# A change to a kernel

A Trainium2 kernel in Tile. Each change is traced through the code before it is run; then its result is given, and at the end why.

## The inputs

From the reference program:

~~~python
kernel_name = 'mk_decoder_postln_d2_seqx_r8_086ed8'
~~~

The reference program's inputs, by name, type and shape:

~~~text
x: float32 [32, 56, 128]
ctx_1024: float32 [32, 1500, 128]
L0_attn_wq: float32 [128, 128]
L0_attn_bq: float32 [128]
L0_attn_wk: float32 [128, 128]
L0_attn_bk: float32 [128]
L0_attn_wv: float32 [128, 128]
L0_attn_bv: float32 [128]
L0_attn_wo: float32 [128, 128]
L0_attn_bo: float32 [128]
L0_xattn_Wk: float32 [128, 128]
L0_xattn_Wv: float32 [128, 128]
L0_xattn_bv: float32 [128]
L0_xattn_Wq: float32 [128, 128]
L0_xattn_bq: float32 [128]
L0_xattn_Wo: float32 [128, 128]
L0_xattn_bo: float32 [128]
L0_ffn_w_up: float32 [8, 512, 128]
L0_ffn_w_down: float32 [8, 128, 512]
L0_ffn_b_up: float32 [8, 512]
L0_ffn_b_down: float32 [8, 128]
L0_ffn_w_router: float32 [8, 128]
L1_attn_ln_g: float32 [128]
L1_attn_ln_b: float32 [128]
L1_attn_mix_w: float32 [128, 1, 3]
L1_attn_mix_b: float32 [128]
L1_attn_Wi: float32 [128, 128]
L1_attn_bi: float32 [128]
L1_attn_Wsin: float32 [128, 32]
L1_attn_bsin: float32 [32]
L1_attn_Wd: float32 [128, 32]
L1_attn_bd: float32 [32]
L1_attn_Wsel: float32 [128, 32]
L1_attn_bsel: float32 [32]
L1_attn_Wso: float32 [32, 128]
L1_attn_bso: float32 [128]
L1_attn_Wg: float32 [128, 128]
L1_attn_bg: float32 [128]
L1_attn_Wout: float32 [128, 128]
L1_attn_bout: float32 [128]
L1_xattn_ln_gamma: float32 [128]
L1_xattn_ln_beta: float32 [128]
L1_xattn_w_q: float32 [128, 1024]
L1_xattn_w_kv: float32 [128, 2048]
L1_xattn_w_out: float32 [1024, 128]
L1_xattn_b_out: float32 [128]
L1_xattn_gate: float32 [1]
L1_ffn_shared_gate: float32 [256, 128]
L1_ffn_shared_up: float32 [256, 128]
L1_ffn_shared_down: float32 [128, 256]
L1_ffn_gate_w: float32 [8, 128, 256]
L1_ffn_up_w: float32 [8, 128, 256]
L1_ffn_down_w: float32 [8, 256, 128]
L1_ffn_router_w: float32 [8, 128]
L1_ffn_routing_bias: float32 [8]
~~~

## The kernel

This version passes the check below.

~~~python
import math
from contextlib import ExitStack
import concourse.bass as bass
import concourse.tile as tile
from concourse import mybir
from concourse.masks import make_identity
from concourse._compat import with_exitstack
F32 = mybir.dt.float32
AF = mybir.ActivationFunctionType
ALU = mybir.AluOpType
AX = mybir.AxisListType
B, S, D, SK = 32, 56, 128, 1500
G = 4
NG = B // G
T = G * S
NJ = G // 2
TP = 2 * S
H0, DH0, WIN = 16, 8, 32
H1, DH1 = 16, 64
E = 8
U0, U1 = 512, 256
SD = 32
PK, CK = 125, 12
NS, CS = 3, 4
EPS = 1e-5
NEG = -1.0e30
SQ = [
    "wq0", "wk0", "wv0", "wo0", "xq0", "xk0", "xv0", "xo0", "wi1", "wg1", "wout1",
]
C_SIN = len(SQ) * D
C_DEC = C_SIN + SD
C_SEL = C_DEC + SD
C_R0 = C_SEL + SD
C_R1 = C_R0 + E
N_SQ = C_R1 + E
VEC = [
    "bq0", "bk0", "bv0", "xbq0", "xbv0", "lng1", "lnb1", "mixb1", "mw0", "mw1", "mw2",
    "bi1", "bg1", "bso1", "xg1", "xb1",
]
C_BUP = len(VEC)
N_VEC = C_BUP + E * U0 // D
SVEC = ["bsin1", "bdec1", "bsel1"]
ROW = ["bo0", "xbo0", "bout1", "xbo1"]
C_RB = len(ROW) * D
C_GATE = C_RB + E
N_ROW = C_GATE + 1
@with_exitstack
def decoder_kernel(
    ctx: ExitStack,
    tc: tile.TileContext,
    x: bass.AP,
    mem: bass.AP,
    sq_w: bass.AP,
    vecs: bass.AP,
    svecs: bass.AP,
    rows: bass.AP,
    wup0: bass.AP,
    wdn0: bass.AP,
    bdn0: bass.AP,
    wso1: bass.AP,
    heads1: bass.AP,
    shared1: bass.AP,
    gate1: bass.AP,
    up1: bass.AP,
    down1: bass.AP,
    out: bass.AP,
):
    nc = tc.nc
    PSUM = bass.MemoryType.PSUM
    P = 128
    const = ctx.enter_context(tc.tile_pool(name="const", bufs=1))
    p_sc = ctx.enter_context(tc.tile_pool(name="p_sc", bufs=4, space=PSUM))
    p_tr = ctx.enter_context(tc.tile_pool(name="p_tr", bufs=2, space=PSUM))
    p_mm = ctx.enter_context(tc.tile_pool(name="p_mm", bufs=2, space=PSUM))
    def bank(pool, tag):
        return pool.tile([P, 512], F32, tag=tag, name=tag)
    ident = const.tile([P, P], F32, name="ident")
    make_identity(nc, ident)
    vec = const.tile([P, N_VEC], F32, name="vec")
    nc.sync.dma_start(vec, vecs)
    sq = const.tile([P, N_SQ], F32, name="sq")
    for lo, hi in ((0, 4 * D), (4 * D, 8 * D), (8 * D, N_SQ)):
        nc.sync.dma_start(sq[:, lo:hi], sq_w[:, lo:hi])
    row = const.tile([P, N_ROW], F32, name="row")
    nc.sync.dma_start(row, rows.to_broadcast([P, N_ROW]))
    svec = const.tile([SD, len(SVEC)], F32, name="svec")
    nc.sync.dma_start(svec, svecs)
    wso = const.tile([SD, D], F32, name="wso")
    nc.sync.dma_start(wso, wso1)
    bdn = const.tile([E, D], F32, name="bdn")
    nc.sync.dma_start(bdn, bdn0)
    wup = const.tile([P, E * U0], F32, name="wup")
    wdn = const.tile([P, E * U0], F32, name="wdn")
    w_sh = const.tile([P, 3 * U1], F32, name="w_sh")
    w_g1 = const.tile([P, E * U1], F32, name="w_g1")
    w_u1 = const.tile([P, E * U1], F32, name="w_u1")
    w_d1 = const.tile([P, E * U1], F32, name="w_d1")
    m1 = const.tile([P, H1, D], F32, name="m1")
    n1 = const.tile([P, H1, D], F32, name="n1")
    def sqw(name):
        i = SQ.index(name)
        return sq[:, i * D : (i + 1) * D]
    def vcol(name):
        i = VEC.index(name)
        return vec[:, i : i + 1]
    def rowb(name):
        i = ROW.index(name)
        return row[:TP, i * D : (i + 1) * D]
    hmask = const.tile([P, H0], F32, name="hmask")
    nc.gpsimd.memset(hmask, 1.0)
    nc.gpsimd.affine_select(
        out=hmask, in_=hmask, compare_op=ALU.is_ge, fill=0.0, base=0,
        pattern=[[-DH0, H0]], channel_multiplier=1,
    )
    nc.gpsimd.affine_select(
        out=hmask, in_=hmask, compare_op=ALU.is_ge, fill=0.0, base=DH0 - 1,
        pattern=[[DH0, H0]], channel_multiplier=-1,
    )
    wmask = const.tile([TP, TP], F32, name="wmask")
    nc.gpsimd.memset(wmask, 0.0)
    for base, step, mult in ((WIN, -1, 1), (WIN, 1, -1)):
        nc.gpsimd.affine_select(
            out=wmask, in_=wmask, compare_op=ALU.is_ge, fill=NEG, base=base,
            pattern=[[step, TP]], channel_multiplier=mult,
        )
    nc.gpsimd.affine_select(
        out=wmask[:, :S], in_=wmask[:, :S], compare_op=ALU.is_ge, fill=NEG,
        base=S - 1, pattern=[[0, S]], channel_multiplier=-1,
    )
    nc.gpsimd.affine_select(
        out=wmask[:, S:], in_=wmask[:, S:], compare_op=ALU.is_ge, fill=NEG,
        base=-S, pattern=[[0, S]], channel_multiplier=1,
    )
    eid = const.tile([TP, NJ, E], F32, name="eid")
    nc.gpsimd.iota(
        eid, pattern=[[0, NJ], [1, E]], base=0, channel_multiplier=0,
        allow_small_or_imprecise_dtypes=True,
    )
    eid_far = const.tile([TP, NJ, E], F32, name="eid_far")
    nc.gpsimd.tensor_scalar(eid_far, eid, float(E), None, ALU.add)
    mhalf = const.tile([P, 1], F32, name="mhalf")
    nc.gpsimd.memset(mhalf, -0.5)
    tgate = const.tile([P, 1], F32, name="tgate")
    nc.scalar.activation(tgate, row[:, C_GATE : C_GATE + 1], AF.Tanh)
    gbias = const.tile([TP, D], F32, name="gbias")
    nc.gpsimd.tensor_scalar(gbias, rowb("xbo1"), tgate[:TP], None, ALU.mult)
    with tc.tile_pool(name="setup", bufs=1) as setup:
        hw = setup.tile([P, 4, H1 // 2, D], F32, name="hw")
        nc.gpsimd.dma_start(hw, heads1)
        nc.gpsimd.dma_start(wup, wup0)
        nc.gpsimd.dma_start(wdn, wdn0)
        for dst, a, b, sc in ((m1, 0, 1, DH1**-0.5), (n1, 2, 3, 1.0)):
            for q in range(2):
                for par in range(2):
                    ps = bank(p_mm, "mm")
                    r0 = par * DH1
                    for i in range(4):
                        nc.tensor.matmul(
                            ps[:, i * D : (i + 1) * D],
                            lhsT=hw[r0 : r0 + DH1, a, 4 * q + i, :],
                            rhs=hw[r0 : r0 + DH1, b, 4 * q + i, :],
                            start=True, stop=True,
                        )
                    nc.vector.tensor_scalar_mul(
                        dst[:, 8 * q + par : 8 * q + 8 : 2, :],
                        ps.rearrange("p (h d) -> p h d", h=4), sc,
                    )
    nc.gpsimd.dma_start(w_sh, shared1)
    nc.gpsimd.dma_start(w_g1, gate1)
    nc.gpsimd.dma_start(w_u1, up1)
    nc.gpsimd.dma_start(w_d1, down1)
    mempool = ctx.enter_context(tc.tile_pool(name="mem", bufs=G))
    big = ctx.enter_context(tc.tile_pool(name="big", bufs=4))
    wide = ctx.enter_context(tc.tile_pool(name="wide", bufs=7))
    tok = ctx.enter_context(tc.tile_pool(name="tok", bufs=8))
    hid = ctx.enter_context(tc.tile_pool(name="hid", bufs=2))
    one = ctx.enter_context(tc.tile_pool(name="one", bufs=1))
    two = ctx.enter_context(tc.tile_pool(name="two", bufs=2))
    tiny = ctx.enter_context(tc.tile_pool(name="tiny", bufs=4))
    def big_tile():
        return big.tile([P, H0 * TP], F32, tag="big", name="big")
    def wide_tile():
        return wide.tile([P, T], F32, tag="wide", name="wide")
    def tok_tile():
        return tok.tile([TP, D], F32, tag="tok", name="tok")
    def pair(t, j):
        return t[:, j * TP : (j + 1) * TP]
    def linear(lhsT, rhs, n, m=P, pool=p_mm, tag="mm"):
        ps = bank(pool, tag)
        nc.tensor.matmul(ps[:m, :n], lhsT=lhsT, rhs=rhs, start=True, stop=True)
        return ps[:m, :n]
    def affine(out, in_, bias, scale=1.0):
        nc.scalar.activation(out, in_, AF.Identity, bias=bias, scale=scale)
    def transposed(tiles):
        ps = bank(p_tr, "tr")
        for j, t in enumerate(tiles):
            nc.tensor.transpose(pair(ps, j), t, ident[:TP, :TP])
        return ps[:, :T]
    def to_features(tiles):
        t = wide_tile()
        nc.any.tensor_copy(t, transposed(tiles))
        return t
    def normalize(r):
        st = tiny.tile([TP, 6], F32, tag="st", name="st")
        nc.vector.bn_stats(st, r)
        mv = tiny.tile([TP, 2], F32, tag="mv", name="mv")
        nc.vector.bn_aggr(mv, st)
        rs = tiny.tile([TP, 1], F32, tag="rs", name="rs")
        nc.gpsimd.tensor_scalar(rs, mv[:, 1:2], EPS, None, ALU.add)
        nc.gpsimd.tensor_tensor(rs, rs, mhalf[:TP], ALU.pow)
        y = tok_tile()
        nc.vector.tensor_scalar(y, r, mv[:, 0:1], rs, ALU.subtract, ALU.mult)
        return y
    def plus(a, b):
        r = tok_tile()
        nc.vector.tensor_tensor(r, a, b, ALU.add)
        return r
    def ahead(a, b):
        r = tok_tile()
        nc.gpsimd.tensor_tensor(r, a, b, ALU.add)
        return r
    def self_attention(xs):
        xT = to_features(xs)
        qT, kT, oT = wide_tile(), wide_tile(), wide_tile()
        affine(qT, linear(sqw("wq0"), xT, T), vcol("bq0"))
        affine(kT, linear(sqw("wk0"), xT, T), vcol("bk0"))
        res = [ahead(t, rowb("bo0")) for t in xs]
        trs = []
        for j in range(NJ):
            v = two.tile([TP, D], F32, tag="v", name="v")
            nc.any.tensor_copy(v, linear(pair(xT, j), sqw("wv0"), D, TP))
            kb = big_tile()
            kb3 = kb.rearrange("p (h k) -> p h k", h=H0)
            nc.gpsimd.tensor_tensor(
                kb3,
                pair(kT, j).unsqueeze(1).to_broadcast([P, H0, TP]),
                hmask.unsqueeze(2).to_broadcast([P, H0, TP]),
                ALU.mult,
            )
            s = big_tile()
            s3 = s[:TP].rearrange("p (h k) -> p h k", h=H0)
            for i in range(4):
                ps = bank(p_sc, "sc")
                w = 4 * TP
                nc.tensor.matmul(
                    ps[:TP, :w], lhsT=pair(qT, j), rhs=kb[:, i * w : (i + 1) * w],
                    start=True, stop=True,
                )
                nc.vector.scalar_tensor_tensor(
                    s3[:, 4 * i : 4 * i + 4, :],
                    ps[:TP, :w].rearrange("p (h k) -> p h k", h=4),
                    DH0**-0.5,
                    wmask.unsqueeze(1).to_broadcast([TP, 4, TP]),
                    ALU.mult, ALU.add,
                )
            mx = tiny.tile([TP, H0], F32, tag="mx16", name="mx16")
            nc.vector.tensor_reduce(mx, s3, AX.X, ALU.max)
            nc.gpsimd.tensor_tensor(
                s3, s3, mx.unsqueeze(2).to_broadcast([TP, H0, TP]), ALU.subtract
            )
            nc.scalar.activation(s[:TP], s[:TP], AF.Exp)
            sm = tiny.tile([TP, H0], F32, tag="sm16", name="sm16")
            nc.vector.tensor_reduce(sm, s3, AX.X, ALU.add)
            nc.vector.reciprocal(sm, sm)
            st = big_tile()
            st3 = st[:TP].rearrange("p (h q) -> p h q", h=H0)
            for i in range(4):
                ps = bank(p_tr, "tr")
                for h in range(4):
                    nc.tensor.transpose(
                        ps[:TP, h * TP : (h + 1) * TP], s3[:, 4 * i + h, :], ident[:TP, :TP]
                    )
                nc.any.tensor_copy(st[:TP, i * 4 * TP : (i + 1) * 4 * TP], ps[:TP, : 4 * TP])
            po = bank(p_mm, "mm")
            for h in range(H0):
                c = slice(h * DH0, (h + 1) * DH0)
                nc.tensor.matmul(po[:TP, c], lhsT=st3[:, h, :], rhs=v[:, c], start=True, stop=True)
            o = two.tile([TP, D], F32, tag="o", name="o")
            nc.vector.tensor_tensor(
                o.rearrange("p (h d) -> p h d", h=H0),
                po[:TP, :D].rearrange("p (h d) -> p h d", h=H0),
                sm.unsqueeze(2).to_broadcast([TP, H0, DH0]),
                ALU.mult,
            )
            trs.append(o)
        affine(oT, transposed(trs), vcol("bv0"))
        return [
            normalize(plus(linear(pair(oT, j), sqw("wo0"), D, TP), res[j])) for j in range(NJ)
        ]
    def attend_scores(qT, n, mT):
        mx = tiny.tile([P, NS], F32, tag="mx", name="mx")
        banks = []
        w = CS * PK
        for k in range(NS):
            ps = bank(p_sc, "sc")
            nc.tensor.matmul(
                ps[:n, :w], lhsT=qT, rhs=mT[:, k * w : (k + 1) * w], start=True, stop=True
            )
            nc.vector.tensor_reduce(mx[:n, k : k + 1], ps[:n, :w], AX.X, ALU.max)
            banks.append(ps)
        nm = tiny.tile([P, 1], F32, tag="nm", name="nm")
        nc.vector.tensor_reduce(nm[:n], mx[:n], AX.X, ALU.max, negate=True)
        pr = big_tile()
        for k in range(NS):
            nc.scalar.activation(
                pr[:n, k * w : (k + 1) * w], banks[k][:n, :w], AF.Exp, bias=nm[:n]
            )
        return pr
    def attend_values(pr, n, mN):
        pt = big_tile()[:PK, : CK * P].rearrange("p (c q) -> p c q", c=CK)
        for k in range(NS):
            ps = bank(p_tr, "tr")
            ps3 = ps[:PK].rearrange("p (c q) -> p c q", c=CS)
            for c in range(CS):
                lo = (k * CS + c) * PK
                nc.tensor.transpose(ps3[:, c, :n], pr[:n, lo : lo + PK], ident[:n, :n])
            dst = pt[:, k * CS : (k + 1) * CS, :n]
            if k == 0:
                nc.scalar.copy(dst, ps3[:, :, :n])
            else:
                nc.vector.tensor_copy(dst, ps3[:, :, :n])
        po = bank(p_mm, "mm")
        for c in range(CK):
            nc.tensor.matmul(
                po[:n, : D + 1], lhsT=pt[:, c, :n], rhs=mN[:, c, :],
                start=(c == 0), stop=(c == CK - 1),
            )
        rz = tiny.tile([P, 1], F32, tag="rz", name="rz")
        nc.vector.reciprocal(rz[:n], po[:n, D : D + 1])
        o = two.tile([P, D], F32, tag="ao", name="ao")
        nc.scalar.activation(o[:n], po[:n, :D], AF.Copy, scale=rz[:n])
        return o
    def attend_out(o, n, dst):
        ps = bank(p_tr, "tr")
        nc.tensor.transpose(ps[:, :n], o[:n], ident[:n, :n])
        nc.vector.tensor_copy(dst, ps[:, :n])
    def attend_all(tiles, n):
        pr, o = {}, {}
        for t in range(len(tiles) + 2):
            if t < len(tiles):
                queries, (mT, _), _ = tiles[t]
                pr[t] = attend_scores(queries(), n, mT)
            if 0 <= t - 1 < len(tiles):
                o[t - 1] = attend_values(pr.pop(t - 1), n, tiles[t - 1][1][1])
            if 0 <= t - 2:
                attend_out(o.pop(t - 2), n, tiles[t - 2][2]())
    def load_context(b):
        mN = mempool.tile([PK, CK, D + 1], F32, tag="mN", name="mN")
        nc.gpsimd.memset(mN[:, :, D : D + 1], 1.0)
        nc.sync.dma_start(mN[:, :, :D], mem[b].rearrange("(p c) d -> p c d", p=PK))
        mT = mempool.tile([P, CK * PK], F32, tag="mT", name="mT")
        w = CS * PK
        for k in range(NS):
            ps = bank(p_tr, "tr")
            for c in range(CS):
                nc.tensor.transpose(
                    ps[:, c * PK : (c + 1) * PK], mN[:, k * CS + c, :D], ident[:PK, :PK]
                )
            nc.any.tensor_copy(mT[:, k * w : (k + 1) * w], ps[:, :w])
        return mT, mN
    def cross_attention_0(xs, mems):
        xT = to_features(xs)
        qp, qT, oT, vT = wide_tile(), wide_tile(), wide_tile(), wide_tile()
        affine(qp, linear(sqw("xq0"), xT, T), vcol("xbq0"))
        nc.scalar.mul(qT, linear(sqw("xk0"), qp, T), 1.0 / math.sqrt(D))
        res = [ahead(t, rowb("xbo0")) for t in xs]
        cols = [slice(b * S, (b + 1) * S) for b in range(G)]
        attend_all(
            [(lambda c=c: qT[:, c], m, lambda c=c: oT[:, c]) for c, m in zip(cols, mems)], S
        )
        affine(vT, linear(sqw("xv0"), oT, T), vcol("xbv0"))
        return [
            normalize(plus(linear(pair(vT, j), sqw("xo0"), D, TP), res[j])) for j in range(NJ)
        ]
    def top2(lg):
        def col(tag):
            return tiny.tile([TP, NJ], F32, tag=tag, name=tag, bufs=2)
        def all_(tag):
            return tiny.tile([TP, NJ, E], F32, tag=tag, name=tag, bufs=2)
        def wide_of(c):
            return c.unsqueeze(2).to_broadcast([TP, NJ, E])
        picks = []
        for n in range(2):
            m = col(f"m{n}")
            nc.vector.tensor_reduce(m, lg, AX.X, ALU.max)
            eq = all_("eq")
            nc.vector.tensor_tensor(eq, lg, wide_of(m), ALU.is_equal)
            nc.vector.scalar_tensor_tensor(eq, eq, -float(E), eid_far, ALU.mult, ALU.add)
            first = col("first")
            nc.vector.tensor_reduce(first, eq, AX.X, ALU.min)
            hot = all_(f"hot{n}")
            nc.vector.tensor_tensor(hot, eid, wide_of(first), ALU.is_equal)
            if n == 0:
                rest = all_("rest")
                nc.vector.scalar_tensor_tensor(rest, hot, NEG, lg, ALU.mult, ALU.add)
                lg = rest
            picks.append((m, hot))
        return picks
    def mix(picks, weights):
        w = tiny.tile([TP, NJ, E], F32, tag="wmix", name="wmix", bufs=2)
        t = tiny.tile([TP, NJ, E], F32, tag="wtmp", name="wtmp", bufs=2)
        for dst, (_, hot), p in zip((w, t), picks, weights):
            nc.vector.tensor_tensor(dst, hot, p.unsqueeze(2).to_broadcast([TP, NJ, E]), ALU.mult)
        nc.vector.tensor_tensor(w, w, t, ALU.add)
        return w
    def router(xT, c0):
        ps = bank(p_mm, "mm")
        for j in range(NJ):
            nc.tensor.matmul(
                ps[:TP, j * E : (j + 1) * E], lhsT=pair(xT, j), rhs=sq[:, c0 : c0 + E],
                start=True, stop=True,
            )
        return ps[:TP, : NJ * E].rearrange("p (j e) -> p j e", j=NJ)
    def down(hT, w, nu, j):
        ps = bank(p_mm, "mm")
        for u in range(nu):
            nc.tensor.matmul(
                ps[:TP, :D], lhsT=pair(hT[:, u, :], j), rhs=w[:, u * D : (u + 1) * D],
                start=(u == 0), stop=(u == nu - 1),
            )
        return ps[:TP, :D]
    def experts_0(xs):
        xT = to_features(xs)
        lg = tiny.tile([TP, NJ, E], F32, tag="lg", name="lg", bufs=2)
        nc.vector.tensor_copy(lg, router(xT, C_R0))
        picks = top2(lg)
        p1 = tiny.tile([TP, NJ], F32, tag="p1", name="p1", bufs=2)
        p2 = tiny.tile([TP, NJ], F32, tag="p2", name="p2", bufs=2)
        nc.vector.tensor_tensor(p2, picks[1][0], picks[0][0], ALU.subtract)
        nc.scalar.activation(p2, p2, AF.Exp)
        nc.vector.tensor_scalar_add(p1, p2, 1.0)
        nc.vector.reciprocal(p1, p1)
        nc.vector.tensor_tensor(p2, p2, p1, ALU.mult)
        w = mix(picks, (p1, p2))
        wT = two.tile([E, T], F32, tag="wT", name="wT")
        ps = bank(p_mm, "mm")
        for j in range(NJ):
            nc.tensor.matmul(
                pair(ps[:E], j), lhsT=w[:, j, :], rhs=ident[:TP, :TP], start=True, stop=True
            )
        nc.vector.tensor_copy(wT, ps[:E, :T])
        acc = [plus(linear(pair(wT, j), bdn, D, TP), xs[j]) for j in range(NJ)]
        nu = U0 // D
        for e in range(E):
            hT = hid.tile([P, nu, T], F32, tag="hT", name="hT")
            for u in range(nu):
                lo = e * U0 + u * D
                nc.scalar.activation(
                    hT[:, u, :],
                    linear(wup[:, lo : lo + D], xT, T, P, p_sc, "sc"),
                    AF.Gelu,
                    bias=vec[:, C_BUP + e * nu + u : C_BUP + e * nu + u + 1],
                )
            for j in range(NJ):
                nc.vector.scalar_tensor_tensor(
                    acc[j], down(hT, wdn[:, e * U0 : (e + 1) * U0], nu, j),
                    w[:, j, e : e + 1], acc[j], ALU.mult, ALU.add,
                )
        return [normalize(a) for a in acc]
    def recurrent_mixer(xs):
        res = []
        for t in xs:
            r = tok_tile()
            nc.vector.scalar_tensor_tensor(r, t, 2.0, rowb("bout1"), ALU.mult, ALU.add)
            res.append(r)
        hp = one.tile([P, G, S + 2], F32, tag="hp", name="hp")
        nc.gpsimd.memset(hp[:, :, 0 : S + 2 : S + 1], 0.0)
        ps = transposed([normalize(t) for t in xs])
        affine(
            hp[:, :, 1 : S + 1], ps.rearrange("p (b s) -> p b s", b=G),
            vcol("lnb1"), vcol("lng1"),
        )
        mT = wide_tile()
        m3 = mT.rearrange("p (b s) -> p b s", b=G)
        nc.vector.tensor_scalar(
            m3, hp[:, :, 0:S], vcol("mw0"), vcol("mixb1"), ALU.mult, ALU.add
        )
        for k in (1, 2):
            nc.vector.scalar_tensor_tensor(
                m3, hp[:, :, k : k + S], vcol(f"mw{k}"), m3, ALU.mult, ALU.add
            )
        u, g = wide_tile(), wide_tile()
        nc.scalar.activation(u, linear(sqw("wi1"), mT, T), AF.Tanh, bias=vcol("bi1"))
        nc.scalar.activation(g, linear(sqw("wg1"), mT, T), AF.Sigmoid, bias=vcol("bg1"))
        def state_in(c0, func, i):
            t = one.tile([SD, T], F32, tag=f"s{i}", name=f"s{i}")
            nc.scalar.activation(
                t, linear(sq[:, c0 : c0 + SD], mT, T, SD), func, bias=svec[:, i : i + 1]
            )
            return t
        xst = state_in(C_SIN, AF.Tanh, 0)
        dec = state_in(C_DEC, AF.Sigmoid, 1)
        sel = state_in(C_SEL, AF.Sigmoid, 2)
        new = one.tile([SD, T], F32, tag="new", name="new")
        nc.vector.tensor_scalar(new, dec, -1.0, 1.0, ALU.mult, ALU.add)
        nc.vector.tensor_tensor(new, new, xst, ALU.mult)
        nc.vector.memset(dec.rearrange("p (b s) -> p b s", b=G)[:, :, 0:1], 0.0)
        sta = one.tile([SD, T], F32, tag="sta", name="sta")
        nc.vector.tensor_tensor_scan(sta, dec, new, 0.0, ALU.mult, ALU.add)
        nc.vector.tensor_tensor(sta, sta, sel, ALU.mult)
        z = wide_tile()
        nc.vector.scalar_tensor_tensor(
            z, linear(wso, sta, T), vcol("bso1"), u, ALU.add, ALU.subtract
        )
        nc.vector.tensor_tensor(z, z, g, ALU.mult)
        nc.vector.tensor_tensor(z, z, u, ALU.add)
        return [
            normalize(plus(linear(pair(z, j), sqw("wout1"), D, TP), res[j])) for j in range(NJ)
        ]
    def cross_attention_1(xs, mems):
        res = [ahead(t, gbias) for t in xs]
        xT = wide_tile()
        affine(xT, transposed([normalize(t) for t in xs]), vcol("xb1"), vcol("xg1"))
        nq = H1 * S
        nt = nq // P
        qTs, oTs, outs = {}, {}, {}
        def make_queries(b):
            qT = two.tile([P, nq], F32, tag="qT", name="qT")
            w = nq // 2
            for half in range(2):
                ps = bank(p_mm, "mm")
                for h in range(H1 // 2):
                    nc.tensor.matmul(
                        ps[:, h * S : (h + 1) * S],
                        lhsT=m1[:, half * (H1 // 2) + h, :],
                        rhs=xT[:, b * S : (b + 1) * S],
                        start=True, stop=True,
                    )
                nc.any.tensor_copy(qT[:, half * w : (half + 1) * w], ps[:, :w])
            qTs[b] = qT
        def project(j):
            ps = bank(p_mm, "mm")
            for h in range(H1):
                nc.tensor.matmul(
                    ps[:, :TP], lhsT=n1[:, h, :], rhs=oTs[j][:, :, h * S : (h + 1) * S],
                    start=(h == 0), stop=(h == H1 - 1),
                )
            yT = two.tile([P, TP], F32, tag="yT", name="yT")
            nc.any.tensor_copy(yT, ps[:, :TP])
            ps = bank(p_tr, "tr")
            nc.tensor.transpose(ps[:TP, :D], yT, ident)
            r = tok_tile()
            nc.vector.scalar_tensor_tensor(
                r, ps[:TP, :D], tgate[:TP], res[j], ALU.mult, ALU.add
            )
            outs[j] = normalize(r)
        def queries(b, t):
            if t == 0 and b == 0:
                make_queries(0)
            if t == nt - 2 and b + 1 < G:
                make_queries(b + 1)
            return qTs[b][:, t * P : (t + 1) * P]
        def output(b, t):
            j, i = divmod(b, 2)
            if t == 0 and i == 0:
                if j > 0:
                    project(j - 1)
                oTs[j] = one.tile([P, 2, nq], F32, tag="oT", name="oT")
            return oTs[j][:, i, t * P : (t + 1) * P]
        attend_all(
            [
                (lambda b=b, t=t: queries(b, t), mems[b], lambda b=b, t=t: output(b, t))
                for b in range(G) for t in range(nt)
            ],
            P,
        )
        project(NJ - 1)
        return [outs[j] for j in range(NJ)]
    def experts_1(xs):
        xT = to_features(xs)
        lg = tiny.tile([TP, NJ, E], F32, tag="lg", name="lg", bufs=2)
        nc.vector.tensor_tensor(
            lg, router(xT, C_R1),
            row[:TP, C_RB : C_RB + E].unsqueeze(1).to_broadcast([TP, NJ, E]), ALU.add,
        )
        nc.scalar.activation(lg, lg, AF.Sigmoid)
        picks = top2(lg)
        p1 = tiny.tile([TP, NJ], F32, tag="p1", name="p1", bufs=2)
        p2 = tiny.tile([TP, NJ], F32, tag="p2", name="p2", bufs=2)
        nc.vector.tensor_tensor(p2, picks[0][0], picks[1][0], ALU.add)
        nc.vector.reciprocal(p2, p2)
        nc.vector.tensor_tensor(p1, picks[0][0], p2, ALU.mult)
        nc.vector.tensor_tensor(p2, picks[1][0], p2, ALU.mult)
        w = mix(picks, (p1, p2))
        nu = U1 // D
        def hidden(wg, wu):
            hT = hid.tile([P, U0 // D, T], F32, tag="hT", name="hT")[:, :nu, :]
            for u in range(nu):
                nc.scalar.activation(
                    hT[:, u, :], linear(wg[:, u * D : (u + 1) * D], xT, T, P, p_sc, "sc"), AF.Silu
                )
                nc.vector.tensor_tensor(
                    hT[:, u, :], hT[:, u, :], linear(wu[:, u * D : (u + 1) * D], xT, T, P, p_sc, "sc"), ALU.mult
                )
            return hT
        hT = hidden(w_sh[:, :U1], w_sh[:, U1 : 2 * U1])
        acc = [plus(down(hT, w_sh[:, 2 * U1 :], nu, j), xs[j]) for j in range(NJ)]
        for e in range(E):
            c = slice(e * U1, (e + 1) * U1)
            hT = hidden(w_g1[:, c], w_u1[:, c])
            for j in range(NJ):
                nc.vector.scalar_tensor_tensor(
                    acc[j], down(hT, w_d1[:, c], nu, j), w[:, j, e : e + 1], acc[j],
                    ALU.mult, ALU.add,
                )
        return [normalize(a) for a in acc]
    def begin(g):
        xs = []
        for j in range(NJ):
            t = tok_tile()
            nc.sync.dma_start(t, x[g * T + j * TP : g * T + (j + 1) * TP, :])
            xs.append(t)
        mems = [load_context(g * G + b) for b in range(G)]
        return self_attention(xs), mems
    xs, mems = begin(0)
    for g in range(NG):
        xs = cross_attention_0(xs, mems)
        xs = experts_0(xs)
        xs = recurrent_mixer(xs)
        xs = cross_attention_1(xs, mems)
        if g + 1 < NG:
            following, mems = begin(g + 1)
        ys = experts_1(xs)
        for j in range(NJ):
            nc.sync.dma_start(out[g * T + j * TP : g * T + (j + 1) * TP, :], ys[j])
        if g + 1 < NG:
            xs = following
def _packed(i):
    import numpy as np
    a = {k: np.asarray(v) for k, v in i.items()}
    f = np.float32
    def units(w):
        e, u, d = w.shape
        return w.reshape(e, u // D, D, d).transpose(2, 0, 1, 3).reshape(D, -1)
    def heads(w):
        return w.reshape(H1 // 2, 2 * DH1, D).transpose(1, 0, 2)
    sq = [
        a["L0_attn_wq"].T, a["L0_attn_wk"].T, a["L0_attn_wv"].T, a["L0_attn_wo"].T,
        a["L0_xattn_Wq"].T, a["L0_xattn_Wk"], a["L0_xattn_Wv"].T, a["L0_xattn_Wo"].T,
        a["L1_attn_Wi"], a["L1_attn_Wg"], a["L1_attn_Wout"],
        a["L1_attn_Wsin"], a["L1_attn_Wd"], a["L1_attn_Wsel"],
        a["L0_ffn_w_router"].T, a["L1_ffn_router_w"].T,
    ]
    mw = a["L1_attn_mix_w"]
    vec = [
        a["L0_attn_bq"], a["L0_attn_bk"], a["L0_attn_bv"], a["L0_xattn_bq"], a["L0_xattn_bv"],
        a["L1_attn_ln_g"], a["L1_attn_ln_b"], a["L1_attn_mix_b"],
        mw[:, 0, 0], mw[:, 0, 1], mw[:, 0, 2],
        a["L1_attn_bi"], a["L1_attn_bg"], a["L1_attn_bso"],
        a["L1_xattn_ln_gamma"], a["L1_xattn_ln_beta"],
    ]
    row = [
        a["L0_attn_bo"], a["L0_xattn_bo"], a["L1_attn_bout"], a["L1_xattn_b_out"],
        a["L1_ffn_routing_bias"], a["L1_xattn_gate"],
    ]
    kvT = a["L1_xattn_w_kv"].T
    inner = H1 * DH1
    packed = {
        "x": a["x"].reshape(B * S, D),
        "mem": a["ctx_1024"],
        "sq_w": np.concatenate(sq, 1),
        "vecs": np.concatenate(
            [np.stack(vec, 1), a["L0_ffn_b_up"].reshape(E * U0 // D, D).T], 1
        ),
        "svecs": np.stack([a["L1_attn_bsin"], a["L1_attn_bd"], a["L1_attn_bsel"]], 1),
        "rows": np.concatenate(row)[None, :],
        "wup0": a["L0_ffn_w_up"].transpose(2, 0, 1).reshape(D, -1),
        "wdn0": units(a["L0_ffn_w_down"].transpose(0, 2, 1)),
        "bdn0": a["L0_ffn_b_down"],
        "wso1": a["L1_attn_Wso"],
        "heads1": np.stack(
            [
                heads(a["L1_xattn_w_q"].T), heads(kvT[:inner]), heads(kvT[inner:]),
                heads(a["L1_xattn_w_out"]),
            ],
            1,
        ),
        "shared1": np.concatenate(
            [
                a["L1_ffn_shared_gate"].T, a["L1_ffn_shared_up"].T,
                units(a["L1_ffn_shared_down"].T[None]),
            ],
            1,
        ),
        "gate1": a["L1_ffn_gate_w"].transpose(1, 0, 2).reshape(D, -1),
        "up1": a["L1_ffn_up_w"].transpose(1, 0, 2).reshape(D, -1),
        "down1": units(a["L1_ffn_down_w"]),
    }
    for k, v in packed.items():
        assert v.dtype == f, k
    return {k: np.ascontiguousarray(v) for k, v in packed.items()}
def kernel(**inputs):
    import concourse.bacc as _bacc
    from concourse.bass_utils import run_bass_kernel_spmd as _run
    nc = _bacc.Bacc("TRN2", target_bir_lowering=False, num_devices=1)
    arrays, args = {}, []
    for name, a in _packed(inputs).items():
        arrays[f"in_{name}_dram"] = a
        args.append(nc.dram_tensor(f"in_{name}_dram", a.shape, F32, kind="ExternalInput").ap())
    args.append(nc.dram_tensor("out_0_dram", (B * S, D), F32, kind="ExternalOutput").ap())
    with tile.TileContext(nc) as tc:
        decoder_kernel(tc, *args)
    r = _run(nc, [arrays], core_ids=[0])
    return r.results[0]["out_0_dram"].reshape(B, S, D)
~~~

## The check

Each version is built for the chip and then run in the instruction-level simulator with its race detector on. The run must end, and the outputs must be finite and agree with the reference within bounds. A version can fail by a data race, a semaphore race, a deadlock, NaN or inf, wrong values, a read of memory that it has not written, or a refusal by the build. The simulator fills memory that was never written with NaN and refuses most reads of bytes that still belong to an earlier tile. Tile gives a tile its slot at its first write; tiles of one tag take their slots in the order in which the code first writes them, while other ready work may be reordered; a deadlock over slots is found when the kernel is built.

## Change 1, to the kernel above

~~~diff
--- before.py
+++ after.py
@@ -172,7 +172,7 @@
     mempool = ctx.enter_context(tc.tile_pool(name="mem", bufs=G))
     big = ctx.enter_context(tc.tile_pool(name="big", bufs=4))
     wide = ctx.enter_context(tc.tile_pool(name="wide", bufs=7))
-    tok = ctx.enter_context(tc.tile_pool(name="tok", bufs=8))
+    tok = ctx.enter_context(tc.tile_pool(name="tok", bufs=12))
     hid = ctx.enter_context(tc.tile_pool(name="hid", bufs=2))
     one = ctx.enter_context(tc.tile_pool(name="one", bufs=1))
     two = ctx.enter_context(tc.tile_pool(name="two", bufs=2))
@@ -219,13 +219,14 @@
         r = tok_tile()
         nc.gpsimd.tensor_tensor(r, a, b, ALU.add)
         return r
-    def self_attention(xs):
+    def self_attention(xs, ys):
         xT = to_features(xs)
         qT, kT, oT = wide_tile(), wide_tile(), wide_tile()
         affine(qT, linear(sqw("wq0"), xT, T), vcol("bq0"))
         affine(kT, linear(sqw("wk0"), xT, T), vcol("bk0"))
         res = [ahead(t, rowb("bo0")) for t in xs]
         trs = []
+        yield
         for j in range(NJ):
             v = two.tile([TP, D], F32, tag="v", name="v")
             nc.any.tensor_copy(v, linear(pair(xT, j), sqw("wv0"), D, TP))
@@ -253,6 +254,8 @@
                     wmask.unsqueeze(1).to_broadcast([TP, 4, TP]),
                     ALU.mult, ALU.add,
                 )
+                if i % 2:
+                    yield
             mx = tiny.tile([TP, H0], F32, tag="mx16", name="mx16")
             nc.vector.tensor_reduce(mx, s3, AX.X, ALU.max)
             nc.gpsimd.tensor_tensor(
@@ -262,6 +265,7 @@
             sm = tiny.tile([TP, H0], F32, tag="sm16", name="sm16")
             nc.vector.tensor_reduce(sm, s3, AX.X, ALU.add)
             nc.vector.reciprocal(sm, sm)
+            yield
             st = big_tile()
             st3 = st[:TP].rearrange("p (h q) -> p h q", h=H0)
             for i in range(4):
@@ -271,6 +275,8 @@
                         ps[:TP, h * TP : (h + 1) * TP], s3[:, 4 * i + h, :], ident[:TP, :TP]
                     )
                 nc.any.tensor_copy(st[:TP, i * 4 * TP : (i + 1) * 4 * TP], ps[:TP, : 4 * TP])
+                if i % 2:
+                    yield
             po = bank(p_mm, "mm")
             for h in range(H0):
                 c = slice(h * DH0, (h + 1) * DH0)
@@ -283,10 +289,11 @@
                 ALU.mult,
             )
             trs.append(o)
+            yield
         affine(oT, transposed(trs), vcol("bv0"))
-        return [
-            normalize(plus(linear(pair(oT, j), sqw("wo0"), D, TP), res[j])) for j in range(NJ)
-        ]
+        yield
+        for j in range(NJ):
+            ys.append(normalize(plus(linear(pair(oT, j), sqw("wo0"), D, TP), res[j])))
     def attend_scores(qT, n, mT):
         mx = tiny.tile([P, NS], F32, tag="mx", name="mx")
         banks = []
@@ -334,7 +341,7 @@
         ps = bank(p_tr, "tr")
         nc.tensor.transpose(ps[:, :n], o[:n], ident[:n, :n])
         nc.vector.tensor_copy(dst, ps[:, :n])
-    def attend_all(tiles, n):
+    def attend_all(tiles, n, filler=iter(())):
         pr, o = {}, {}
         for t in range(len(tiles) + 2):
             if t < len(tiles):
@@ -344,6 +351,7 @@
                 o[t - 1] = attend_values(pr.pop(t - 1), n, tiles[t - 1][1][1])
             if 0 <= t - 2:
                 attend_out(o.pop(t - 2), n, tiles[t - 2][2]())
+            next(filler, None)
     def load_context(b):
         mN = mempool.tile([PK, CK, D + 1], F32, tag="mN", name="mN")
         nc.gpsimd.memset(mN[:, :, D : D + 1], 1.0)
@@ -432,7 +440,7 @@
         nc.vector.reciprocal(p1, p1)
         nc.vector.tensor_tensor(p2, p2, p1, ALU.mult)
         w = mix(picks, (p1, p2))
-        wT = two.tile([E, T], F32, tag="wT", name="wT")
+        wT = two.tile([E, T], F32, tag="wT", name="wT", bufs=1)
         ps = bank(p_mm, "mm")
         for j in range(NJ):
             nc.tensor.matmul(
@@ -495,7 +503,7 @@
         nc.vector.tensor_scalar(new, dec, -1.0, 1.0, ALU.mult, ALU.add)
         nc.vector.tensor_tensor(new, new, xst, ALU.mult)
         nc.vector.memset(dec.rearrange("p (b s) -> p b s", b=G)[:, :, 0:1], 0.0)
-        sta = one.tile([SD, T], F32, tag="sta", name="sta")
+        sta = xst
         nc.vector.tensor_tensor_scan(sta, dec, new, 0.0, ALU.mult, ALU.add)
         nc.vector.tensor_tensor(sta, sta, sel, ALU.mult)
         z = wide_tile()
@@ -507,7 +515,7 @@
         return [
             normalize(plus(linear(pair(z, j), sqw("wout1"), D, TP), res[j])) for j in range(NJ)
         ]
-    def cross_attention_1(xs, mems):
+    def cross_attention_1(xs, mems, filler):
         res = [ahead(t, gbias) for t in xs]
         xT = wide_tile()
         affine(xT, transposed([normalize(t) for t in xs]), vcol("xb1"), vcol("xg1"))
@@ -563,7 +571,10 @@
                 for b in range(G) for t in range(nt)
             ],
             P,
+            filler,
         )
+        for _ in filler:
+            pass
         project(NJ - 1)
         return [outs[j] for j in range(NJ)]
     def experts_1(xs):
@@ -604,27 +615,32 @@
                     ALU.mult, ALU.add,
                 )
         return [normalize(a) for a in acc]
-    def begin(g):
+    def first(g, ys):
         xs = []
         for j in range(NJ):
             t = tok_tile()
             nc.sync.dma_start(t, x[g * T + j * TP : g * T + (j + 1) * TP, :])
             xs.append(t)
-        mems = [load_context(g * G + b) for b in range(G)]
-        return self_attention(xs), mems
-    xs, mems = begin(0)
+        yield from self_attention(xs, ys)
+    def contexts(g):
+        return [load_context(g * G + b) for b in range(G)]
+    xs = []
+    for _ in first(0, xs):
+        pass
+    mems = contexts(0)
     for g in range(NG):
         xs = cross_attention_0(xs, mems)
         xs = experts_0(xs)
         xs = recurrent_mixer(xs)
-        xs = cross_attention_1(xs, mems)
+        following = []
+        filler = first(g + 1, following) if g + 1 < NG else iter(())
+        xs = cross_attention_1(xs, mems, filler)
         if g + 1 < NG:
-            following, mems = begin(g + 1)
+            mems = contexts(g + 1)
         ys = experts_1(xs)
         for j in range(NJ):
             nc.sync.dma_start(out[g * T + j * TP : g * T + (j + 1) * TP, :], ys[j])
-        if g + 1 < NG:
-            xs = following
+        xs = following
 def _packed(i):
     import numpy as np
     a = {k: np.asarray(v) for k, v in i.items()}
~~~

### Trace

1. The diff, hunk by hunk.
 - `tok` goes from 8 to 12 slots of [112,128] F32 (512 B each).
 - `self_attention` becomes a generator with `yield`s and appends its results to `ys`.
 - `attend_all` gains `filler` and calls `next(filler, None)` at the end of each trip.
 - `wT` goes to `bufs=1`.
 - `sta` becomes an alias of `xst`.
 - `cross_attention_1` takes the filler, drains it, then runs `project(NJ - 1)`.
 - `begin` splits into `first` and `contexts`, and the main loop uses them.
 - Unchanged are `big` (4 slots), `wide` (7), `p_tr` (2 banks), `p_sc` (4) and `p_mm` (2).

2. Sizes: G=4, so NJ=2, T=224, TP=112 and NG=8. In `cross_attention_1`, nq=16·56=896 and nt=7, so there are 28 tiles and 30 trips.

3. `tok`. Over the whole interleave `res` holds 2, the next group's `xs` 2 and its `res` 2, plus one `plus` result and one `normalize` result, and some `outs` that replace entries of `res`. This stays under 12, so `tok` closes.

4. Space. In bytes per partition:
 - const is about 87,900;
 - mem is 4·(6192+6000)=48,768;
 - big is 4·7168=28,672;
 - wide is 6272;
 - tok is 6144;
 - hid is 7168;
 - one is 928+3·896+896+7168=11,680;
 - two is 3·1024+896+7168+896=12,032;
 - tiny is about 1.7 to 2.5 KB.

 The total is about 211,000. The Trainium skill's SBUF page gives about 208 KiB usable, 212,992 bytes. The growth over the passing version is 2048−896−896=256 bytes. Space closes.

5. `sta = xst`. Who still needs `xst`? Its only reader is `nc.vector.tensor_tensor(new, new, xst, ALU.mult)`, which precedes the scan. The scan reads `dec` and `new` and writes `sta`, so no input overlaps the output. Tile orders the write after that read. `wT` with one slot: its readers are the `linear(pair(wT, j), bdn, ...)` calls of the same `experts_0`, done long before the next group's write. Both close.

6. Contexts. Does `contexts(g + 1)` overwrite slots still read? It is called after `cross_attention_1` has emitted all its reads of `mems`, and Tile makes the new first writes wait for them. `self_attention` does not use `mems`, so moving it first is harmless. The names resolve: `following` collects two tiles before `xs = following`, because after `for _ in filler: pass` the generator is exhausted. On the last group `xs` becomes an empty list that nobody reads.

7. `wide`. Live are `xT` of `cross_attention_1`, and `xT`, `qT`, `kT`, `oT` of the next group: 5 of 7. The four tags `v`, `o`, `ao`, `qT` in `two` have two slots each. The two `o` tiles are both kept in `trs`, which fits NJ=2.

8. Filler steps, one per trip:
 - t=0: loads, `qT`, `kT`, `res`;
 - t=1: `v`, `kb`, `s`, score blocks i=0,1;
 - t=2: blocks i=2,3;
 - t=3: softmax up to `reciprocal`;
 - t=4: `st` with transposes i=0,1;
 - t=5: transposes i=2,3;
 - t=6: `po`, `o`.

 Steps t=7 to t=12 repeat this for j=1, t=13 writes `oT`, and t=14 ends. All of it lies inside the 30 trips.

9. `big` slots in a trip without filler tiles: `pr[t]` is written by `attend_scores`, while `pr[t-1]` is still held; then `pt` for t-1. That is three of four. After the trip only `pr[t]` remains. A filler tile alive across a trip adds to those three, so two such tiles ask for five.

10. Trip t=2: held are `pr[1]`, `kb`, `s`, then `pr[2]`, which makes four. `pt` of tile 1 needs a fifth. Can anything be freed without it? `kb` is freed by the matmuls of blocks i=2,3, which come later in code. Those matmuls take `p_sc` banks, after the three of `attend_scores(2)`. Those three banks are released by the `Exp` activations into `pr[2]`, which has its slot. The block results go into `s`, which also has its slot. So this ready work can be scheduled ahead, `kb` is released, and `pt` gets its place. This trip closes.

11. Trips t=3 and t=4: held across the trip is only `s`. With `pr[t-1]`, `pr[t]` and `pt` that is exactly four. At the end of t=4 `st = big_tile()` gets its first write by the copy for i=0, after `pr[3]` and its `pt` are done. The yield at `if i % 2:` with i=1 leaves `s` needed by the transposes of i=2,3.

12. Trip t=5: held are `pr[4]`, `s`, `st`; `attend_scores(5)` takes the fourth for `pr[5]`. `attend_values(4)` now wants a fifth for `pt`. What could release a slot?
 - `pr[4]` is released after `nc.tensor.transpose(ps3[:, c, :n], pr[n...` style reads for k=0,1,2, that is, the loop `for k in range(NS)` in `attend_values`. Each k takes one `tr` bank, and `p_tr` has two. k=0 and k=1 fill both. k=2 needs the bank of k=0 or k=1, freed by `nc.scalar.copy(dst, ps3[:, :, :n])` or the vector copy, and both write `pt`, which has no slot.
 - `s` is released after the filler's transposes i=2,3. They take `tr` banks too, and their first writes come in tag order behind k=2 and behind `attend_out(3)`. Both banks are held by k=0 and k=1, so they cannot run.
 - `st` needs those same transposes, and then the `po` matmuls.
 - `pr[5]` needs `attend_values(5)`, whose `pt` follows in `big` order.

13. Does reordering offer an escape as in step 10? There the releasing work used `p_sc`, independent of `pt`. Here it uses `p_tr`, whose order runs k=0, k=1, k=2, `attend_out`, filler i=2. The two banks cannot be emptied without `pt`. Could `pt` be placed before `pr[5]` or `st`? Code order of tag `big` is `st`, `pr[5]`, `pt`, so it could not. The cycle is `pt` slot → `s` or `pr[4]` → `tr` bank → copy into `pt`, whatever else is ready.

14. Correction of the quotation in step 12: the code line is `nc.tensor.transpose(ps3[:, c, :n], pr[:n, lo : lo + PK], ident[:n, :n])`. The finding is unaffected.

15. Weighing. Space, `tok`, `wide`, the `sta` alias and the contexts hold. The slots of `big` do not: the diff keeps `bufs=4` while two filler tiles and the three attention tiles are wanted together at the sixth trip of the first group. No schedule that keeps tag order avoids it, and nothing runs before the build detects it. The forecast is a deadlock over slots found at build.

Verdict before the run: it deadlocks (chance of passing: 6 in 100).

### Result

The version deadlocked.

~~~text
DeadlockException: Deadlock detected!
Tile mN_3026 (needed by I-3027, InstMemset from kernel.py::357) is waiting for a slot of tag 'mN' (without tag= or offset=, a tile's tag is its name) of pool 'mem' (bufs=4); all of that tag's slots are held by mN_398, mN_420, mN_442, mN_464.
Tile hp_6793 (needed by I-6794, InstMemset from kernel.py::475) is waiting for a slot of tag 'hp' (without tag= or offset=, a tile's tag is its name) of pool 'one' (bufs=1); all of that tag's slots are held by hp_3912.
Tile tr_1510 (needed by I-1511, InstMatmult from kernel.py::323) is waiting for a slot of tag 'tr' (without tag= or offset=, a tile's tag is its name) of pool 'p_tr' (bufs=2); all of that tag's slots are held by tr_1498, tr_1504.
Tile big_1497 (needed by I-1509, InstTensorCopy from kernel.py::328) is waiting for a slot of tag 'big' (without tag= or offset=, a tile's tag is its name) of pool 'big' (bufs=4); all of that tag's slots are held by big_1261, big_1404, big_1447, big_1493.
Tile sc_1626 (needed by I-1627, InstMatmult from kernel.py::303) is waiting for a slot of tag 'sc' (without tag= or offset=, a tile's tag is its name) of pool 'p_sc' (bufs=4); all of that tag's slots are held by sc_1549, sc_1552, sc_1555, sc_1623.
If the tiles on a line above must be live at the same time, raise bufs= for their tag or give some of them another tag.
  line 717, in kernel: with tile.TileContext(nc) as tc:
~~~

## Trying a fix

Step 12 found it: big_1497 is the `pt` of trip t=5, big_1261, big_1404, big_1447 and big_1493 are `s`, `pr[4]`, `st` and `pr[5]`; tr_1498 and tr_1504 block tr_1510. The yield after transposes i=0,1 sets it off. `s` must be releasable before the next `pt`.

~~~diff
--- before.py
+++ after.py
@@ -276,5 +276,5 @@
                     )
                 nc.any.tensor_copy(st[:TP, i * 4 * TP : (i + 1) * 4 * TP], ps[:TP, : 4 * TP])
-                if i % 2:
+                if i == 3:
                     yield
             po = bank(p_mm, "mm")
~~~

All four transpose blocks now precede the next trip in `tr` order, so `s` is released without `pt`. Across that trip only `st` stays beside `pr[t-1]`, `pr[t]` and `pt`: four slots. The yield between score blocks still holds `kb` and `s`, but its release needs only `sc` banks, as step 10 argues. The filler now ends at t=12, and space is unchanged at about 211,000 of about 212,800 bytes. A tight space total or a hidden order fault is the remaining risk. Chance of passing: 88 in 100.

The patched version passed the check.

The run confirms that the build ends and the outputs agree; the patched version was not run on a chip. It tested neither the space total nor the `sc` argument separately. The patch cures the fault: `s` becomes releasable before the next trip asks for `pt`. It gives up one yield per pair, so attention work no longer comes between transposes i=0,1 and i=2,3. The code shows no second place to mend.

## Why change 1 failed

The deciding rule is that tiles of one tag take their slots at their first writes, in code order. It comes from the stated check. A later transpose that would release `s` therefore cannot take a `tr` bank ahead of an earlier one that waits. In the passing kernel, `self_attention` was emitted whole, outside `attend_all`, so `s` and `st` did not span its trips.

On a chip. The build stops while the instructions are being ordered, so no program exists and nothing reaches a chip.

The trace in hindsight. Steps 12 and 13 decided it: five `big` tiles, two `tr` banks stuck, and tag order closing the cycle. The inexact quotation in step 12 was put right in step 14. Recounted, 256 bytes of growth, trips 1 to 6 for the first pair, and 5 wanted against 4 slots all hold. Step 10's release of `kb` agrees with both runs: the first stopped at t=5 without `kb` among the holders, and the patched version passed with `kb` and `s` still held together across a trip. It also kept `sta = xst`, the single `wT` slot, `bufs=12` for `tok` and `bufs=4` for `big`.

To carry over. When a generator is interleaved with a loop that shares its slots, count for each trip the tiles held across the yield plus those the loop needs. Then check whether the work that would release one needs another exhausted tag, here the two `tr` banks.
